# Early-fusion text and image block with latent attention and top-2 expert routing

A Trainium2 kernel in raw Bass, and a series of changes to it. Each change is traced through the code, then its result is given.

The kernel embeds 16 images of 36 patches and 128 text tokens each, working on them in 8 pairs, each as row groups of 128, 128 and 72 rows. The tensor engine does the products and transposes into the eight banks of `ps`, while the vector and scalar engines evacuate them and, with the pool engine, run the softmax and the layer norms and keep the rows in `h_all`, `xn_all` and `pre_all`. Later phases compute matrix exponentials of three generators by a Taylor sum and repeated squaring, scatter normalised rows to 48 slot tiles in `xg`, and run the experts over those tiles. Large buffers are carved out of one SBUF tensor, `arena`. Ordering between engines is explicit: producers increment named semaphores and consumers wait for counts, and the `Chain` helper does the same between dependent instructions of one engine.

## The inputs

The reference program's inputs, by name, type and shape:

~~~text
x: float32 [16, 3, 96, 96]
x_txt: int32 [16, 128]
L0_tok_W: float32 [768, 256]
L0_txt_w: float32 [8000, 256]
L0_attn_W_dq: float32 [128, 256]
L0_attn_W_uq: float32 [256, 128]
L0_attn_W_dkv: float32 [128, 256]
L0_attn_W_uk: float32 [256, 128]
L0_attn_W_uv: float32 [256, 128]
L0_attn_W_o: float32 [256, 256]
L0_ffn_ln_gamma: float32 [256]
L0_ffn_ln_beta: float32 [256]
L0_ffn_abel_w: float32 [256, 256]
L0_ffn_abel_b: float32 [256]
L0_ffn_moe_gate_w: float32 [256, 8]
L0_ffn_moe_gate_b: float32 [8]
L0_ffn_ew1: float32 [8, 256, 512]
L0_ffn_eb1: float32 [8, 512]
L0_ffn_ew2: float32 [8, 512, 256]
L0_ffn_eb2: float32 [8, 256]
L0_ffn_gens: float32 [3, 256, 256]
L0_ffn_gc_w: float32 [512, 1]
L0_ffn_gc_b: float32 [1]
~~~

## The kernel

This version passes the check below. Parts that the changes do not touch are left out, as marked.

~~~python
from contextlib import ExitStack
import concourse.bass as bass
from concourse import mybir
F32 = mybir.dt.float32
BF16 = mybir.dt.bfloat16
I32 = mybir.dt.int32
ACT = mybir.ActivationFunctionType
ALU = mybir.AluOpType
AX = mybir.AxisListType.X
RMAX = bass.bass_isa.ReduceOp.max
NB, NPATCH, NTXT = 16, 36, 128
NQ = NPATCH + NTXT
PAIRS = NB // 2
TP = 2 * NQ
PROWS = 2 * NPATCH
ROWS = (128, 128, PROWS)
TILES = 3 * PAIRS
D = 256
FC = 768 // 128
HEADS, HD = 16, 16
VW = HD + 1
VROW = HEADS * VW + 16
E, HID = 8, 512
SLOT_TILES = (2 * NB * NQ + E * 127) // 128
EPS = 1e-5
TERMS = 6
FACT = [1.0]
for _k in range(1, TERMS + 1):
    FACT.append(FACT[-1] * _k)
class Chain:
    def __init__(self, eng, sem):
        self.eng, self.sem, self.base, self.n = eng, sem, 0, 0
    def __call__(self, ins):
        ins.then_inc(self.sem, 1)
        self.n += 1
        self.eng.wait_ge(self.sem, self.base + self.n)
    def loop(self, base):
        self.base, self.n = base, 0
def early_fusion_program(nc, ins, out):
    ctx = ExitStack()
    with ctx:
        def sb(name, shape, dt=F32):
            return ctx.enter_context(nc.sbuf_tensor(name, shape, dt))
        def sem(name):
            return ctx.enter_context(nc.semaphore(name))
# ... lines 46 to 57 left out
        R = sb("R", [128, 2, D])
        AW = 29504
        arena = sb("arena", [128, AW])
        top = [0]
        def take(n, rows=128):
            a = top[0]
            top[0] += n
            assert top[0] <= AW, top[0]
            return arena[0:rows, a:a + n]
# ... lines 67 to 102 left out
        X = take(3 * 2 * D).rearrange("p (g k n) -> p g k n", g=3, k=2)
        XT = take(3 * 2 * D).rearrange("p (g k n) -> p g k n", g=3, k=2)
        EX = take(3 * 2 * D).rearrange("p (g k n) -> p g k n", g=3, k=2)
        EXT = take(3 * 2 * D).rearrange("p (g k n) -> p g k n", g=3, k=2)
# ... lines 107 to 115 left out
        G = [take(TILES * D).rearrange("p (t d) -> p t d", t=TILES) for _ in range(2)]
# ... lines 117 to 122 left out
        mv = sb("mv", [128, 3, 2])
        veps = sb("veps", [128, 3])
        lnv = sb("lnv", [128, 3])
        rstd = sb("rstd", [128, 3])
        nt1 = sb("nt1", [128, 3])
        nt2 = sb("nt2", [128, 3])
        carry = sb("carry", [128, 2])
        mx = sb("mx", [128, 4, 2])
        mxp = sb("mxp", [NPATCH, 4, 2])
        rec = sb("rec", [128, HEADS])
        ysum = sb("ysum", [128, D])
        em8 = sb("em8", [128, E])
        valid = sb("valid", [128, TILES])
        slot0 = sb("slot0", [128, SLOT_TILES])
        tri = sb("tri", [128, 128])
        ones = sb("ones", [128, 128])
        TE = [128, TILES, E]
# ... lines 140 to 151 left out
        ps = ctx.enter_context(nc.psum_tensor("ps", [128, 8, 512], F32))
        xg = nc.dram_tensor("xg", (SLOT_TILES * 128, D), F32, kind="Internal").ap()
        eod = nc.dram_tensor("eod", (SLOT_TILES * 128, D), F32, kind="Internal").ap()
        names = """ld_attn ld_ids ld_gens ld_ffn ld_exp ld_route gath0 gath pads
            prep_mm prep_cp cleared ones_set
            emb_mm emb_cp emb_tr emb_ev ln1_var ln1_rs x_ready x_tr xT_cp lat_mm lat_cp
            q_mm q_cp k_mm k_cp v_mm v_cp
            scores shifted probs p_tr pt_txt pt_patch pv yt
            y_tr y_ev ln2_var ln2_rs x2_ready ln3_var ln3_rs x3_ready xn_ready xn_tr xnT_cp ag_mm ag_ev
            h_res xn_kept
            dve_step act_step pool_step
            norm_part norm_all scale_ready x_scaled hr_mm hr_ev e_tr eT_cp sq_mm sq_ev sqT_mm sqT_cp fin_ready
            rmul rmul_ev
            rt_m rt_mm rt_ev slots_ready gap_ready gates sent
            tok_ld0 tok_ld1 tok_tr tokT_cp up_mm up_ev gelu hid_tr hidT_cp down_mm eo_ready eo_st0 eo_st1
            abel_done back0 back1 back2 mix m_tr mT_cp mr_mm mr_ev z_ready z_exp res_ready out_st0 out_st1 zdone""".split()
        S = {n: sem(n) for n in names}
        s = type("Sems", (), S)
        block = ctx.enter_context(nc.Block())
        def tile3(t3, expr, u):
            return t3[0:ROWS[u], bass.ds(3 * expr + u, 1), :].rearrange("p a d -> p (a d)")
        def pair_loop(eng, body):
            body(0, 0, True, False)
            with eng.Fori(0, (PAIRS - 2) // 2) as i:
                for u in range(2):
                    body(2 * i + (1 + u), (1 + u) % 2, False, False)
            body(PAIRS - 1, (PAIRS - 1) % 2, False, True)
        @block.sync
        def _(sp):
            sp.dma_start(ids[:], ins["ids"]).then_inc(s.ld_ids, 16)
            sp.dma_start(ident[:], ins["ident"]).then_inc(s.ld_attn, 16)
            sp.dma_start(patches, ins["patches"].rearrange("(c p) n -> p c n", p=128)).then_inc(s.ld_attn, 16)
            sp.dma_start(wtok, ins["wtok"].rearrange("(c p) n -> p c n", p=128)).then_inc(s.ld_attn, 16)
            for dst, name in ((p_uq, "uq"), (p_uk, "uk"), (p_uv, "uv"), (p_o, "o_t"), (wdq, "dq_t"),
                              (wdkv, "dkv_t"), (wag, "ag")):
                sp.dma_start(dst, ins[name].rearrange("(c p) n -> p c n", p=128)).then_inc(s.ld_attn, 16)
            for dst, name in ((p_dq, "dq_pad"), (wuq, "uq_pad"), (identb[:], "identb"), (maskb[:], "maskb")):
                sp.dma_start(dst, ins[name]).then_inc(s.ld_attn, 16)
            for dst, name in ((gam, "gamma"), (bet, "beta"), (agb, "ag_b"), (gcw, "gc_w"), (gcb, "gc_b")):
                sp.dma_start(dst[:], ins[name].partition_broadcast(128)).then_inc(s.ld_ffn, 16)
            for dst, name in ((valid, "valid"), (tri, "tri"), (em8, "em8"), (slot0, "slot0")):
                sp.dma_start(dst[:], ins[name]).then_inc(s.ld_route, 16)
            sp.wait_ge(s.cleared, 1)
            zero = xn_all[:, :, :]
            for c in range(SLOT_TILES // TILES):
                sp.dma_start(xg[c * TILES * 128:(c + 1) * TILES * 128, :].rearrange("(t p) d -> p t d", p=128),
                             zero).then_inc(s.pads, 16)
            sp.wait_ge(s.ag_ev, PAIRS)
            sp.wait_ge(s.xn_kept, PAIRS)
            sp.dma_start(X, ins["gens"].rearrange("g (k p) n -> p g k n", p=128)).then_inc(s.ld_gens, 16)
            sp.dma_start(XT, ins["gens_t"].rearrange("g (k p) n -> p g k n", p=128)).then_inc(s.ld_gens, 16)
            for e in range(E):
                sp.dma_start(w1[:, e, :].rearrange("p (k n) -> p k n", k=2),
                             ins["ew1"][e].rearrange("(k p) n -> p k n", p=128)).then_inc(s.ld_exp, 16)
                sp.dma_start(w2[:, e, :].rearrange("p (k n) -> p k n", k=4),
                             ins["ew2"][e].rearrange("(k p) n -> p k n", p=128)).then_inc(s.ld_exp, 16)
            sp.dma_start(eb1.rearrange("p e n -> p (e n)"),
                         ins["eb1"].rearrange("e n -> (e n)").partition_broadcast(128)).then_inc(s.ld_exp, 16)
            sp.dma_start(eb2.rearrange("p e n -> p (e n)"),
                         ins["eb2"].rearrange("e n -> (e n)").partition_broadcast(128)).then_inc(s.ld_exp, 16)
            sp.wait_ge(s.sent, 16 * 2 * TILES)
            sp.wait_ge(s.fin_ready, 2)
            with sp.Fori(0, SLOT_TILES // 2) as i:
                for p, ld in ((0, s.tok_ld0), (1, s.tok_ld1)):
                    t = 2 * i + p
                    sp.wait_ge(s.tok_tr, t - 1 if p else t)
                    sp.dma_start(tok[p], xg[bass.ds(t * 128, 128), :]).then_inc(ld, 16)
            with sp.Fori(0, PAIRS // 2) as i:
                for p, st in ((0, s.out_st0), (1, s.out_st1)):
                    j = 2 * i + p
                    sp.wait_ge(s.res_ready, j + 1)
                    for u in range(2):
                        b = 2 * j + u
                        sp.dma_start(out[bass.ds(b, 1), NPATCH:NQ, :].rearrange("b n d -> (b n) d"),
                                     res[p][:, u, :]).then_inc(st, 16)
                        sp.dma_start(out[bass.ds(b, 1), 0:NPATCH, :].rearrange("b n d -> (b n) d"),
                                     res[p][NPATCH * u:NPATCH * (u + 1), 2, :]).then_inc(st, 16)
            sp.wait_ge(s.out_st0, 64 * PAIRS // 2)
            sp.wait_ge(s.out_st1, 64 * PAIRS // 2)
        @block.gpsimd
        def _(pool):
# ... lines 233 to 235 left out
            for b in range(NB):
                pool.indirect_dma_start(
                    out=h_all[:, 3 * (b // 2) + b % 2, :], out_offset=None, in_=ins["txt_w"],
                    in_offset=bass.IndirectOffsetOnAxis(ap=ids[:, b:b + 1], axis=0),
                ).then_inc(s.gath0 if b < 2 else s.gath, 16)
            pool.memset(pre_all[:], 0.0)
            pool.memset(mv[:], 1.0)
# ... lines 243 to 249 left out
            pool.wait_ge(s.ld_ffn, 80)
            pool.wait_ge(s.pads, 16 * (SLOT_TILES // TILES))
            def finish_rows(c):
                pool.wait_ge(s.x2_ready, c + 1)
# ... lines 254 to 264 left out
                for u in range(3):
                    ins_ = pool.tensor_copy(tile3(xn_all, c, u), xnw[0:ROWS[u], u, :])
                ins_.then_inc(s.xn_kept, 1)
            with pool.Fori(0, PAIRS) as c:
                step.loop(c)
                finish_rows(c)
            pool.wait_ge(s.norm_part, 1)
            pool.partition_all_reduce(rows[:, 7:8], rows[:, 6:7], 128, RMAX).then_inc(s.norm_all, 1)
            pool.wait_ge(s.slots_ready, 1)
            for t in range(TILES):
                n = ROWS[t % 3]
                for k in range(2):
                    pool.indirect_dma_start(
                        out=xg, out_offset=bass.IndirectOffsetOnAxis(ap=slots[k][0:n, t:t + 1], axis=0),
                        in_=xn_all[0:n, t, :], in_offset=None).then_inc(s.sent, 16)
            pool.wait_ge(s.eo_st0, 16 * SLOT_TILES // 2)
            pool.wait_ge(s.eo_st1, 16 * SLOT_TILES // 2)
            pool.wait_ge(s.down_mm, SLOT_TILES)
            for t in range(TILES):
                n = ROWS[t % 3]
# ... lines 285 to 290 left out
        def _(pe):
            def acc(o, pairs):
                for n, (a, b) in enumerate(pairs):
                    last = pe.matmul(o, a, b, start=(n == 0), stop=(n == len(pairs) - 1))
                return last
# ... lines 296 to 298 left out
            pe.wait_ge(s.prep_cp, 1)
            pe.matmul(ps[:, 6, :], p_g, p_dq, start=True, stop=True).then_inc(s.prep_mm, 1)
            pe.wait_ge(s.prep_cp, 3)
            def embed(a):
                for m in range(2):
                    last = acc(ps[:, 4, m * PROWS:(m + 1) * PROWS],
                               [(wtok[:, c, m * 128:(m + 1) * 128], patches[:, c, bass.ds(a * PROWS, PROWS)])
                                for c in range(FC)])
                last.then_inc(s.emb_mm, 1)
                pe.wait_ge(s.emb_cp, a + 1)
                for m in range(2):
                    last = pe.transpose(ps[0:PROWS, 5, m * 128:(m + 1) * 128], embT[:, m, :], ident[:])
                last.then_inc(s.emb_tr, 1)
            def turn_x(a):
                pe.wait_ge(s.x_ready, a + 1)
                for c in range(2):
                    for u, at in ((2, 0), (0, PROWS), (1, PROWS + 128)):
                        n = ROWS[u]
                        last = pe.transpose(ps[:, 4 + c, at:at + n], xw[0:n, u, c * 128:(c + 1) * 128],
                                            ident[0:n, 0:n])
                last.then_inc(s.x_tr, 1)
            def latents(a):
                pe.wait_ge(s.xT_cp, a + 1)
                acc(ps[:, 4, 0:TP], [(wdq[:, c, :], xT[:, c, :]) for c in range(2)])
                acc(ps[:, 5, 0:TP], [(wdkv[:, c, :], xT[:, c, :]) for c in range(2)]).then_inc(s.lat_mm, 1)
            def queries_keys_values(a):
# ... lines 325 to 338 left out
                for b in range(2):
                    at = b * NQ
                    pe.matmul(ps[:, 4, b * D:(b + 1) * D], lat[:, 1, at + NPATCH:at + NQ], ve, start=True, stop=True)
                    last = pe.matmul(ps[0:NPATCH, 5, b * D:(b + 1) * D], lat[:, 1, at:at + NPATCH], ve,
                                     start=True, stop=True)
                last.then_inc(s.v_mm, 1)
            def score(n, p, b, half):
                pe.wait_ge(s.shifted, n)
                for i in range(4):
                    pe.matmul(ps[:, i, 0:2 * NQ + 2 * NPATCH], identb[:], maskb[:], start=True, stop=False,
                              skip_group_check=True)
                at = b * NQ
                for gg in range(2):
                    g = 2 * half + gg
                    for i in range(4):
                        r = slice(32 * i, 32 * i + 32)
                        pe.matmul(ps[:, i, gg * NQ:(gg + 1) * NQ], qT[p][r, g, at + NPATCH:at + NQ],
                                  kT[p][r, g, at:at + NQ], start=False, stop=True, skip_group_check=True)
                for gg in range(2):
                    g = 2 * half + gg
                    for i in range(4):
                        r = slice(32 * i, 32 * i + 32)
                        o = 2 * NQ + gg * NPATCH
                        last = pe.matmul(ps[0:NPATCH, i, o:o + NPATCH], qT[p][r, g, at:at + NPATCH],
                                         kT[p][r, g, at:at + NPATCH], start=False, stop=True, skip_group_check=True)
                last.then_inc(s.scores, 1)
            def turn_probs(q, gp, rp):
                for i in range(4):
                    pe.transpose(ps[:, 4, i * NTXT:(i + 1) * NTXT], Pt[rp][:, i, gp, NPATCH:NQ], ident[:])
                for i in range(4):
                    pe.transpose(ps[0:NPATCH, 5, i * NTXT:(i + 1) * NTXT], Pt[rp][:, i, gp, 0:NPATCH], ident[:])
                for i in range(4):
                    last = pe.transpose(ps[0:NPATCH, 6 + gp, i * NPATCH:(i + 1) * NPATCH], Pp[rp][:, i, gp, :],
                                        ident[0:NPATCH, 0:NPATCH])
                last.then_inc(s.p_tr, 1)
            def weigh_values(q, gp, p, b, g):
                pe.wait_ge(s.pt_txt, q + 1)
                pe.wait_ge(s.pt_patch, q + 1)
                for i in range(4):
                    h = 4 * g + i
                    pe.matmul(ps[32 * i:32 * i + 32, 6 + gp, NPATCH:NQ], Vt[p][:, b, VW * h:VW * h + 32],
                              PTt[gp][:, i, :], start=True, stop=False, skip_group_check=True)
                for i in range(4):
                    h = 4 * g + i
                    last = pe.matmul(ps[32 * i:32 * i + 32, 6 + gp, 0:NQ], Vp[p][0:NPATCH, b, VW * h:VW * h + 32],
                                     PTp[gp][:, i, :], start=False, stop=True, skip_group_check=True)
                last.then_inc(s.pv, 1)
            def turn_y(c, p):
                for u, at in ((0, PROWS), (1, PROWS + 128), (2, 0)):
                    for g in range(4):
                        last = pe.transpose(ps[0:ROWS[u], 4 + u, g * 128:(g + 1) * 128],
                                            yTs[p][:, g, at:at + ROWS[u]], ident[:])
                last.then_inc(s.y_tr, 1)
            def turn_xn(c):
                pe.wait_ge(s.xn_ready, c + 1)
                for k in range(2):
                    for u, at in ((2, 0), (0, PROWS), (1, PROWS + 128)):
                        n = ROWS[u]
                        last = pe.transpose(ps[:, 6 + k, at:at + n], xnw[0:n, u, k * 128:(k + 1) * 128],
                                            ident[0:n, 0:n])
                last.then_inc(s.xn_tr, 1)
            def abel_and_gate(c, first_free):
                pe.wait_ge(s.xnT_cp, c + 1)
                for u, at, bank in ((0, PROWS, 6), (1, PROWS + 128, 7), (2, 0, 5)):
                    n = ROWS[u]
                    last = acc(ps[0:n, bank, 0:D + E], [(xnT[:, k, at:at + n], wag[:, k, :]) for k in range(2)])
                last.then_inc(s.ag_mm, 1)
            def round_(j, k, par, first, last):
# ... lines 407 to 429 left out
                if k == 3:
# ... lines 431 to 435 left out
                        if not first:
                            pe.wait_ge(s.xnT_cp, c + 1)
                        queries_keys_values(a)
                        pe.wait_ge(s.k_cp, 2 * a + 2)
                        pe.wait_ge(s.v_cp, a + 1)
                    if not first:
                        abel_and_gate(c, None)
                if not no_prev:
                    if k == 0 and not last:
                        pe.wait_ge(s.emb_ev, a + 1)
                    if k == 1 and not first:
                        pe.wait_ge(s.y_ev, c + 1)
                    if k == 2 and not last:
                        pe.wait_ge(s.xT_cp, a + 1)
                    if k == 3 and not first:
# ... lines 451 to 462 left out
            def pair(j, par, first, last):
                for k in range(4):
                    round_(j, k, par, first, last)
# ... lines 466 to 471 left out
            for gp in range(2):
                pe.wait_ge(s.pt_txt, q + gp)
                pe.wait_ge(s.pt_patch, q + gp)
                turn_probs(q + gp, gp, 1)
                weigh_values(q + gp, gp, lp, 1, 2 + gp)
            pe.wait_ge(s.yt, q + 2)
            turn_y(PAIRS - 1, lp)
            turn_xn(PAIRS - 1)
            pe.wait_ge(s.y_ev, PAIRS)
            abel_and_gate(PAIRS - 1, None)
            pe.wait_ge(s.ag_ev, PAIRS)
            def product(bank, lhsT, rhs):
                for m in range(2):
                    last = acc(ps[:, bank, m * D:(m + 1) * D],
                               [(lhsT[:, k, m * 128:(m + 1) * 128], rhs[:, k, :]) for k in range(2)])
                return last
            def turn(bank, src):
                for a in range(2):
                    for b in range(2):
                        last = pe.transpose(ps[:, bank, a * D + b * 128:a * D + (b + 1) * 128],
                                            src[:, b, a * 128:(a + 1) * 128], ident[:])
                return last
            pe.wait_ge(s.rt_m, 1)
            ms = msum[:, :, :].rearrange("p t e -> p (t e)")
            pe.matmul(ps[:, 6, 0:TILES * E], tri[:], ms, start=True, stop=True)
            pe.matmul(ps[:, 7, 0:TILES * E], ones[:], ms, start=True, stop=True).then_inc(s.rt_mm, 1)
            pe.wait_ge(s.x_scaled, 1)
            for d in range(TERMS - 1):
                for g in range(3):
                    if d:
                        pe.wait_ge(s.hr_ev, 3 * (d - 1) + g + 1)
                    product(g, XT[:, g], EX[:, g]).then_inc(s.hr_mm, 1)
            for g in range(3):
                pe.wait_ge(s.hr_ev, 3 * (TERMS - 2) + g + 1)
                turn(3 + g, EX[:, g]).then_inc(s.e_tr, 1)
            pe.wait_ge(s.eT_cp, 3)
            squarings = pe.value_load(expo[0:1, 1:2], min_val=1, max_val=126)
            with pe.Fori(0, squarings) as i:
                for g in range(3):
                    pe.wait_ge(s.sqT_cp, 3 * i)
                    product(g, EXT[:, g], EX[:, g]).then_inc(s.sq_mm, 1)
                for g in range(3):
                    pe.wait_ge(s.sq_ev, 3 * i + g + 1)
                    turn(3 + g, EX[:, g]).then_inc(s.sqT_mm, 1)
            pe.wait_ge(s.fin_ready, 1)
            product(0, EXT[:, 1], EX[:, 2]).then_inc(s.rmul, 1)
            pe.wait_ge(s.rmul_ev, 1)
            product(1, EXT[:, 0], EX[:, 1]).then_inc(s.rmul, 1)
            pe.wait_ge(s.ld_exp, 16 * (2 * E + 2))
            pe.wait_ge(s.fin_ready, 2)
            def in_tile(ldcount, t, p):
                pe.wait_ge((s.tok_ld0, s.tok_ld1)[p], ldcount)
                pe.wait_ge(s.tokT_cp, t)
                for c in range(2):
                    last = pe.transpose(ps[:, 0, c * 128:(c + 1) * 128], tok[p][:, c * 128:(c + 1) * 128], ident[:])
                last.then_inc(s.tok_tr, 1)
            def up(t, p):
                e = pe.value_load(exi[0:1, bass.ds(t, 1)], min_val=0, max_val=E - 1)
                pe.wait_ge(s.tokT_cp, t + 1)
                if not (isinstance(t, int) and t < 2):
                    pe.wait_ge(s.up_ev, t - 1)
                for k in range(2):
                    w = w1[:, bass.ds(e, 1), k * HID:(k + 1) * HID].rearrange("p a n -> p (a n)")
                    last = pe.matmul(ps[:, 1 + p, :], tokT[p][:, k, :], w, start=(k == 0), stop=(k == 1))
                last.then_inc(s.up_mm, 1)
                return e
            def turn_hid(t, p):
                pe.wait_ge(s.gelu, t + 1)
                pe.wait_ge(s.hidT_cp, t)
                for c in range(4):
                    last = pe.transpose(ps[:, 3, c * 128:(c + 1) * 128], hid[p][:, c * 128:(c + 1) * 128], ident[:])
                last.then_inc(s.hid_tr, 1)
            def down(t, p, peeled):
                e = pe.value_load(exi[0:1, bass.ds(t, 1)], min_val=0, max_val=E - 1)
                pe.wait_ge(s.hidT_cp, t + 1)
                if not peeled:
                    pe.wait_ge(s.eo_ready, t - 1)
                for k in range(4):
                    w = w2[:, bass.ds(e, 1), k * D:(k + 1) * D].rearrange("p a n -> p (a n)")
                    last = pe.matmul(ps[:, 4 + p, 0:D], hidT[p][:, k, :], w, start=(k == 0), stop=(k == 3))
                last.then_inc(s.down_mm, 1)
# ... lines 553 to 599 left out
        def _(act):
            step = Chain(act, s.act_step)
            act.preload_act_table_set("natural_log_exp_and_others")
            def copy(o, i_):
                return act.activation(o, i_, ACT.Copy)
            def norm_scale(var_ready, rs_ready, a, ch):
                act.wait_ge(var_ready, a + 1)
                ch(act.activation(lnv[:], veps[:], ACT.Ln))
                act.activation(rstd[:], lnv[:], ACT.Exp, scale=-0.5).then_inc(rs_ready, 1)
            def embed(a):
                act.wait_ge(s.emb_mm, a + 1)
                copy(embT, ps[:, 4, 0:2 * PROWS].rearrange("p (c n) -> p c n", c=2)).then_inc(s.emb_cp, 1)
            def x_out(a):
                act.wait_ge(s.x_tr, a + 1)
                dst = xT.rearrange("p c (b n) -> p c b n", b=2)
                copy(dst[:, :, :, 0:NPATCH],
                     ps[:, 4:6, 0:PROWS].rearrange("p c (b n) -> p c b n", b=2))
                copy(dst[:, :, :, NPATCH:NQ],
                     ps[:, 4:6, PROWS:TP].rearrange("p c (b n) -> p c b n", b=2)).then_inc(s.xT_cp, 1)
            def lat_out(a):
                act.wait_ge(s.lat_mm, a + 1)
                copy(lat, ps[:, 4:6, 0:TP]).then_inc(s.lat_cp, 1)
            def q_out(a, p):
                for half in range(2):
                    act.wait_ge(s.q_mm, 2 * a + half + 1)
                    copy(qT[p][:, 2 * half:2 * half + 2, :], ps[:, 4 + 2 * half:6 + 2 * half, 0:TP]).then_inc(s.q_cp, 1)
            def v_out(a, p):
                act.wait_ge(s.v_mm, a + 1)
                copy(Vt[p][:, :, 0:HEADS * VW].rearrange("p b (h d) -> p b h d", d=VW)[:, :, :, 0:HD],
                     ps[:, 4, :].rearrange("p (b h d) -> p b h d", b=2, d=HD))
                copy(Vp[p][0:NPATCH, :, 0:HEADS * VW].rearrange("p b (h d) -> p b h d", d=VW)[:, :, :, 0:HD],
                     ps[0:NPATCH, 5, :].rearrange("p (b h d) -> p b h d", b=2, d=HD)).then_inc(s.v_cp, 1)
            def probs(n, rp):
                act.wait_ge(s.shifted, n + 1)
                act.activation(Pt[rp], Pt[rp], ACT.Exp, scale=0.25)
                act.activation(Pp[rp], Pp[rp], ACT.Exp, scale=0.25).then_inc(s.probs, 1)
            def pt_out(q, gp):
                act.wait_ge(s.p_tr, q + 1)
                copy(PTt[gp], ps[:, 4, :].rearrange("p (i n) -> p i n", i=4)).then_inc(s.pt_txt, 1)
            def y_out(q, gp, p, b, g):
                act.wait_ge(s.pv, q + 1)
                copy(yTs[p][:, g, b * NPATCH:(b + 1) * NPATCH], ps[:, 6 + gp, 0:NPATCH])
                copy(yTs[p][:, g, PROWS + b * 128:PROWS + (b + 1) * 128],
                     ps[:, 6 + gp, NPATCH:NQ]).then_inc(s.yt, 1)
            act.wait_ge(s.ones_set, 1)
            embed(0)
# ... lines 646 to 650 left out
            def round_(j, k, par, first, last):
# ... lines 652 to 667 left out
                if k == 3:
                    if not last:
                        lat_out(a)
                    if not first:
                        act.wait_ge(s.xn_tr, c + 1)
                        copy(xnT, ps[:, 6:8, 0:TP]).then_inc(s.xnT_cp, 1)
                    if not last:
                        q_out(a, 1 - par)
# ... lines 676 to 682 left out
            def pair(j, par, first, last):
                if first:
                    step.loop(1)
                elif last:
                    step.loop(3 * (PAIRS - 1) - 1)
                else:
                    step.loop(3 * j - 1)
                for k in range(4):
                    round_(j, k, par, first, last)
                assert step.n == (1 if first else 2 if last else 3)
# ... lines 693 to 700 left out
            norm_scale(s.ln3_var, s.ln3_rs, c, step)
            act.wait_ge(s.xn_tr, c + 1)
            copy(xnT, ps[:, 6:8, 0:TP]).then_inc(s.xnT_cp, 1)
            act.wait_ge(s.gap_ready, 1)
            act.activation(wt2[:], m2[:], ACT.Exp).then_inc(s.gates, 1)
            for g in range(3):
                act.wait_ge(s.e_tr, g + 1)
                copy(EXT[:, g], ps[:, 3 + g, :].rearrange("p (k n) -> p k n", k=2)).then_inc(s.eT_cp, 1)
            squarings = act.value_load(expo[0:1, 1:2], min_val=1, max_val=126) if hasattr(act, "value_load") else None
            with act.Fori(0, squarings) as i:
                for g in range(3):
                    act.wait_ge(s.sqT_mm, 3 * i + g + 1)
                    copy(EXT[:, g], ps[:, 3 + g, :].rearrange("p (k n) -> p k n", k=2)).then_inc(s.sqT_cp, 1)
            act.wait_ge(s.ag_ev, PAIRS)
            act.activation(pre_all[:, :, 0:D], pre_all[:, :, 0:D], ACT.Gelu).then_inc(s.abel_done, 1)
            def tokT_out(t, p, peeled):
                act.wait_ge(s.tok_tr, t + 1)
                if not peeled:
                    act.wait_ge(s.up_mm, t - 1)
                copy(tokT[p], ps[:, 0, 0:D].rearrange("p (c n) -> p c n", c=2)).then_inc(s.tokT_cp, 1)
            def gelu(t, p, peeled):
                act.wait_ge(s.up_ev, t + 1)
                if not peeled:
                    act.wait_ge(s.hid_tr, t - 1)
                act.activation(hid[p], pre[p], ACT.Gelu).then_inc(s.gelu, 1)
            def hidT_out(t, p, peeled):
                act.wait_ge(s.hid_tr, t + 1)
                if not peeled:
                    act.wait_ge(s.down_mm, t - 1)
                copy(hidT[p], ps[:, 3, :].rearrange("p (c n) -> p c n", c=4)).then_inc(s.hidT_cp, 1)
            def store(t, p):
                act.wait_ge(s.eo_ready, t + 1)
                act.dma_start(eod[bass.ds(t * 128, 128), :], eo[p]).then_inc((s.eo_st0, s.eo_st1)[p], 16)
# ... lines 734 to 757 left out
            def rotated(j, p):
                act.wait_ge(s.m_tr, j + 1)
                copy(moeT[p], ps[:, 0:2, 0:TP]).then_inc(s.mT_cp, 1)
                act.wait_ge(s.z_ready, j + 1)
                act.activation(zg[:, 3 * p:3 * p + 3], zg[:, 3 * p:3 * p + 3], ACT.Exp, scale=-1.0).then_inc(s.z_exp, 1)
# ... lines 763 to 766 left out
        def _(dve):
# ... lines 768 to 770 left out
            dve.wait_ge(s.prep_mm, 2)
            dve.tensor_copy(ve, ps[:, 5, 0:D]).then_inc(s.prep_cp, 1)
            dve.wait_ge(s.prep_mm, 3)
            dve.tensor_copy(ket, ps[:, 6, :]).then_inc(s.prep_cp, 1)
            dve.wait_ge(s.ones_set, 1)
            def spread(src, var_ready):
                dve.memset(carry[:, 0:1], 0.0)
                for u in range(3):
                    last = dve.bn_stats(stats[0:ROWS[u], u, :], src(u))
                step(last)
                dve.memset(carry[:, 1:2], 0.0)
                for u in range(3):
                    last = dve.bn_aggr(mv[0:ROWS[u], u, :], stats[0:ROWS[u], u, :])
                step(last)
                dve.tensor_scalar(veps[:], mv[:, :, 1], EPS, None, ALU.add).then_inc(var_ready, 1)
            def refine(rs_ready, a):
                dve.wait_ge(rs_ready, a + 1)
                step(dve.scalar_tensor_tensor(out=nt1[:], in0=rstd[:], scalar=-0.5, in1=rstd[:], op0=ALU.mult, op1=ALU.mult))
                step(dve.tensor_tensor(nt2[:], nt1[:], veps[:], ALU.mult))
                step(dve.scalar_tensor_tensor(out=rstd[:], in0=nt2[:], scalar=1.5, in1=rstd[:], op0=ALU.add, op1=ALU.mult))
            def normalise(dst, src):
                for u in range(3):
                    n = ROWS[u]
                    last = dve.tensor_scalar(dst[0:n, u, :], src(u), mv[0:n, u, 0:1], rstd[0:n, u:u + 1],
                                             ALU.subtract, ALU.mult)
                return last
            def embed(a):
                dve.wait_ge(s.emb_tr, a + 1)
                dve.tensor_copy(tile3(h_all, a, 2), ps[0:PROWS, 5, 0:D]).then_inc(s.emb_ev, 1)
                dve.wait_ge(s.emb_ev, a + 1)
                spread(lambda u: tile3(h_all, a, u), s.ln1_var)
                refine(s.ln1_rs, a)
                normalise(xw, lambda u: tile3(h_all, a, u)).then_inc(s.x_ready, 1)
            def k_out(a, p):
                for half in range(2):
                    dve.wait_ge(s.k_mm, 2 * a + half + 1)
                    dve.tensor_copy(kT[p][:, 2 * half:2 * half + 2, :], ps[:, 4 + 2 * half:6 + 2 * half, 0:TP]).then_inc(s.k_cp, 1)
            def shift(n, rp):
                dve.wait_ge(s.scores, n + 1)
                st = ps[:, 0:4, 0:2 * NQ].rearrange("p i (g n) -> p i g n", g=2)
                sp_ = ps[0:NPATCH, 0:4, 2 * NQ:2 * NQ + 2 * NPATCH].rearrange("p i (g n) -> p i g n", g=2)
                dve.tensor_reduce(mx[:], st, AX, ALU.max)
                step(dve.tensor_reduce(mxp[:], sp_, AX, ALU.max))
                dve.tensor_tensor(Pt[rp], st, mx[:].unsqueeze(3).to_broadcast([128, 4, 2, NQ]), ALU.subtract)
                dve.tensor_tensor(Pp[rp], sp_, mxp[:].unsqueeze(3).to_broadcast([NPATCH, 4, 2, NPATCH]),
                                  ALU.subtract).then_inc(s.shifted, 1)
            def pt_out(q, gp):
                dve.wait_ge(s.p_tr, q + 1)
                dve.tensor_copy(PTp[gp][:, :, NPATCH:NQ], ps[0:NPATCH, 5, :].rearrange("p (i n) -> p i n", i=4))
                dve.tensor_copy(PTp[gp][:, :, 0:NPATCH],
                                ps[0:NPATCH, 6 + gp, 0:4 * NPATCH].rearrange("p (i n) -> p i n", i=4)).then_inc(s.pt_patch, 1)
            def add_attention(c):
                dve.wait_ge(s.y_tr, c + 1)
# ... lines 824 to 838 left out
            def second_norm(c):
                dve.wait_ge(s.x2_ready, c + 1)
                spread(lambda u: x2w[0:ROWS[u], u, :], s.ln3_var)
                refine(s.ln3_rs, c)
                dve.wait_ge(s.h_res, c + 1)
                normalise(x2w, lambda u: x2w[0:ROWS[u], u, :]).then_inc(s.x3_ready, 1)
            def ag_out(c):
                dve.wait_ge(s.ag_mm, c + 1)
                for u, bank in ((0, 6), (1, 7), (2, 5)):
                    n = ROWS[u]
                    last = dve.tensor_tensor(tile3(pre_all, c, u), ps[0:n, bank, 0:D + E], agb[0:n, :], ALU.add)
                last.then_inc(s.ag_ev, 1)
# ... lines 851 to 853 left out
            def round_(j, k, par, first, last):
# ... lines 855 to 858 left out
                if k == 0 and not last:
                    if first:
                        dve.wait_ge(s.gath, 16 * (NB - 2))
                        dve.wait_ge(s.ld_ffn, 80)
                    embed(a)
# ... lines 864 to 875 left out
            A_STEPS, C_STEPS = 5, 8 + 5 + 5
            PER = A_STEPS + C_STEPS + 4
# ... lines 878 to 896 left out
            dve.wait_ge(s.ld_route, 64)
            dve.wait_ge(s.ag_ev, PAIRS)
            logits = pre_all[:, :, D:D + E]
            def bt(x):
                return x[:].unsqueeze(2).to_broadcast(TE)
            def be(x):
                return x[:].unsqueeze(1).to_broadcast(TE)
            def first_best(src, m, e, oh):
                step(dve.tensor_reduce(m[:], src, AX, ALU.max))
                step(dve.tensor_tensor(r2[:], src, bt(m), ALU.is_equal))
                step(dve.tensor_tensor(r2[:], r2[:], be(em8), ALU.mult))
                step(dve.tensor_reduce(e[:], r2[:], AX, ALU.min))
                step(dve.tensor_tensor(oh[:], bt(e), be(em8), ALU.is_equal))
# ... lines 910 to 943 left out
            CE = [128, SLOT_TILES, E - 1]
# ... lines 945 to 953 left out
            step(dve.tensor_reduce(rows[:, 0:6].rearrange("p (g k) -> p g k", g=3), X, AX, ALU.add,
                                   apply_absolute_value=True))
            dve.tensor_reduce(rows[:, 6:7], rows[:, 0:6], AX, ALU.max).then_inc(s.norm_part, 1)
            dve.wait_ge(s.norm_all, 1)
            step(dve.tensor_scalar(expo[:, 0:1], rows[:, 7:8].bitcast(I32), 23, None, ALU.logical_shift_right))
            step(dve.tensor_scalar(expo[:, 1:2], expo[:, 0:1], -124, 1, ALU.add, ALU.max))
# ... lines 960 to 969 left out
            for g in range(3):
                last = dve.scalar_tensor_tensor(out=EX[:, g], in0=ident2, scalar=1.0 / FACT[TERMS - 1], in1=EX[:, g],
                                                op0=ALU.mult, op1=ALU.add)
            last.then_inc(s.x_scaled, 1)
            for d in range(TERMS - 1):
                for g in range(3):
                    dve.wait_ge(s.hr_mm, 3 * d + g + 1)
                    src_ = ps[:, g, :].rearrange("p (k n) -> p k n", k=2)
                    if d < TERMS - 2:
                        ins_ = dve.scalar_tensor_tensor(out=EX[:, g], in0=ident2, scalar=1.0 / FACT[TERMS - 2 - d],
                                                        in1=src_, op0=ALU.mult, op1=ALU.add)
                    else:
                        ins_ = dve.tensor_copy(EX[:, g], src_)
                    ins_.then_inc(s.hr_ev, 1)
            squarings = dve.value_load(expo[0:1, 1:2], min_val=1, max_val=126)
            dve.wait_ge(s.hr_ev, 3 * (TERMS - 1))
            with dve.Fori(0, squarings) as i:
                for g in range(3):
                    dve.wait_ge(s.sq_mm, 3 * i + g + 1)
                    dve.wait_ge(s.sqT_mm, 3 * i)
                    dve.scalar_tensor_tensor(out=EX[:, g], in0=EX[:, g], scalar=2.0,
                                             in1=ps[:, g, :].rearrange("p (k n) -> p k n", k=2),
                                             op0=ALU.mult, op1=ALU.add).then_inc(s.sq_ev, 1)
                dve.wait_ge(s.sq_ev, 3 * i + 3)
            dve.wait_ge(s.sqT_cp, 3 * squarings)
            for g in range(3):
                dve.tensor_tensor(EX[:, g], EX[:, g], ident2, ALU.add)
                last = dve.tensor_tensor(EXT[:, g], EXT[:, g], ident2, ALU.add)
            last.then_inc(s.fin_ready, 1)
            dve.wait_ge(s.rmul, 1)
            dve.tensor_copy(EX[:, 1], ps[:, 0, :].rearrange("p (k n) -> p k n", k=2)).then_inc(s.rmul_ev, 1)
            dve.wait_ge(s.rmul, 2)
            dve.tensor_copy(R[:], ps[:, 1, :].rearrange("p (k n) -> p k n", k=2)).then_inc(s.fin_ready, 1)
            dve.wait_ge(s.abel_done, 1)
            dve.wait_ge(s.fin_ready, 2)
            for t in range(TILES):
                step(dve.tensor_tensor_reduce(ysum[:], pre_all[:, t, 0:D], gcw[:, 0:D], 1.0, 0.0, ALU.mult, ALU.add,
                                              zab[:, t:t + 1]))
            def up_out(t, p, peeled):
                e = dve.value_load(exi[0:1, bass.ds(t, 1)], min_val=0, max_val=E - 1)
                dve.wait_ge(s.up_mm, t + 1)
                if not peeled:
                    dve.wait_ge(s.gelu, t - 1)
                dve.tensor_tensor(pre[p], ps[:, 1 + p, :], eb1[:, bass.ds(e, 1), :].rearrange("p a n -> p (a n)"),
                                  ALU.add).then_inc(s.up_ev, 1)
            def down_out(t, p, stored):
                e = dve.value_load(exi[0:1, bass.ds(t, 1)], min_val=0, max_val=E - 1)
                dve.wait_ge(s.down_mm, t + 1)
                if stored is not None:
                    dve.wait_ge((s.eo_st0, s.eo_st1)[p], stored)
                dve.tensor_tensor(eo[p], ps[:, 4 + p, 0:D], eb2[:, bass.ds(e, 1), :].rearrange("p a n -> p (a n)"),
                                  ALU.add).then_inc(s.eo_ready, 1)
# ... lines 1022 to 1038 left out
            def mix(j, p, b0):
# ... lines 1040 to 1061 left out
                step(dve.tensor_tensor(z3, zmo[:, 0:3], zab[:, bass.ds(3 * j, 3)], ALU.add))
                dve.tensor_scalar(z3, z3, gcb[:, 0:1], None, ALU.add).then_inc(s.z_ready, 1)
                for u in range(3):
                    n = ROWS[u]
# ... lines 1066 to 1078 left out
            MIX_STEPS = 8
# ... lines 1080 to 1090 left out
def kernel(**inputs):
    import numpy as np
    import ml_dtypes
    import concourse.bacc as bacc
    from concourse.bass_utils import run_bass_kernel_spmd as run
    f = {k: np.asarray(v) for k, v in inputs.items()}
    c = np.ascontiguousarray
    def head_columns(w):
        o = np.zeros((w.shape[0], HEADS, 32), w.dtype)
        o[:, :, 0:HD] = w.reshape(w.shape[0], HEADS, HD)
        return o.reshape(w.shape[0], HEADS * 32)
    pat = f["x"].reshape(NB, 3, 6, 16, 6, 16).transpose(0, 1, 3, 5, 2, 4).reshape(NB, NPATCH, 768)
    pat = pat.transpose(2, 0, 1).reshape(768, NB * NPATCH)
    order = np.arange(128)
    mask = np.zeros((128, 2 * NQ + 2 * NPATCH), np.float32)
    low = np.float32(-1e30)
    later = order[None, :] > order[:, None]
    for g in range(2):
        mask[:, g * NQ + NPATCH:(g + 1) * NQ][later] = low
        mask[0:NPATCH, 2 * NQ + g * NPATCH:2 * NQ + (g + 1) * NPATCH][later[0:NPATCH, 0:NPATCH]] = low
    arrays = {
        "patches": c(pat), "ids": c(f["x_txt"].T), "wtok": f["L0_tok_W"], "txt_w": f["L0_txt_w"],
# ... lines 1113 to 1125 left out
        "em8": np.tile(np.arange(E, dtype=np.float32) - 8, (128, 1)),
        "slot0": np.tile(128 * np.arange(SLOT_TILES, dtype=np.float32), (128, 1)),
    }
    nc = bacc.Bacc("TRN2", target_bir_lowering=False, num_devices=1)
    ins = {k: nc.dram_tensor("in_" + k, a.shape, mybir.dt.from_np(a.dtype), kind="ExternalInput").ap()
           for k, a in arrays.items()}
    out = nc.dram_tensor("out", (NB, NQ, D), F32, kind="ExternalOutput").ap()
# ... lines 1133 to 1136 left out
~~~

## The check

Each version is built for the chip and then run in the instruction-level simulator with its race detector on. The run must end, and the outputs must be finite and agree with the reference within bounds. A version can fail by a data race (a PSUM bank conflict among them), a semaphore race, a deadlock, NaN or inf, wrong values, a read of memory that it has not written, or a refusal by the build. The simulator fills memory that was never written with NaN and refuses most reads of bytes that still belong to an earlier tile.

## Change 1, to the kernel above

~~~diff
--- before.py
+++ after.py
@@ -778,7 +778,6 @@
                 for u in range(3):
                     last = dve.bn_stats(stats[0:ROWS[u], u, :], src(u))
                 step(last)
-                dve.memset(carry[:, 1:2], 0.0)
                 for u in range(3):
                     last = dve.bn_aggr(mv[0:ROWS[u], u, :], stats[0:ROWS[u], u, :])
                 step(last)
~~~

The change drops the `dve.memset` of `carry[:, 1:2]` that `spread` issued between its `bn_stats` and `bn_aggr` loops, leaving `step(last)` between them. Two things are to be checked: whether all three `bn_stats` writes to `stats` are complete before the first `bn_aggr` reads them, and whether `mv` is overwritten only after the previous `normalise` has finished reading it.

The three `bn_stats` run on the vector engine, each writing its own `stats[0:ROWS[u], u, :]`. `step(last)` puts an increment on the third and makes the same engine wait for `self.base + self.n`. The Trainium skill's page "PSUM — Partial Sum Buffer" states that the vector queue is strict FIFO and that an increment attached to an engine instruction fires on its completion. The wait therefore covers all three writes before the first `bn_aggr` reads. The removed `memset` had no `then_inc` and never went through `step`, so the counts stay at two in `spread` and three in `refine`.

`normalise` reads `mv[0:n, u, 0:1]` in three `tensor_scalar` instructions on the same queue. The next `bn_aggr` belongs to a later `spread` and stands behind that call's `step(last)`. That wait needs the third `bn_stats`, which is queued after `normalise`, to be complete, so `mv` has been read. In `spread`, `refine` and `normalise` no remaining instruction takes `carry[:, 1:2]` as an operand, so the statistics are unchanged.

Verdict: it passes the check.

Result: the version passed the check.

## Change 2, to the kernel above

~~~diff
--- before.py
+++ after.py
@@ -1,4 +1,5 @@
 from contextlib import ExitStack
+from types import SimpleNamespace
 import concourse.bass as bass
 from concourse import mybir
 F32 = mybir.dt.float32
@@ -160,14 +161,16 @@
             y_tr y_ev ln2_var ln2_rs x2_ready ln3_var ln3_rs x3_ready xn_ready xn_tr xnT_cp ag_mm ag_ev
             h_res xn_kept
             dve_step act_step pool_step
-            norm_part norm_all scale_ready x_scaled hr_mm hr_ev e_tr eT_cp sq_mm sq_ev sqT_mm sqT_cp fin_ready
+            norm_part norm_all scale_ready x_scaled hr_mm hr_ev sq_mm sq_ev sqT_mm sqT_cp fin_ready
             rmul rmul_ev
             rt_m rt_mm rt_ev slots_ready gap_ready gates sent
             tok_ld0 tok_ld1 tok_tr tokT_cp up_mm up_ev gelu hid_tr hidT_cp down_mm eo_ready eo_st0 eo_st1
             abel_done back0 back1 back2 mix m_tr mT_cp mr_mm mr_ev z_ready z_exp res_ready out_st0 out_st1 zdone""".split()
-        S = {n: sem(n) for n in names}
-        s = type("Sems", (), S)
+        s = SimpleNamespace(**{n: sem(n) for n in names})
         block = ctx.enter_context(nc.Block())
+        def after(eng, sem_, count):
+            if not (isinstance(count, int) and count <= 0):
+                eng.wait_ge(sem_, count)
         def tile3(t3, expr, u):
             return t3[0:ROWS[u], bass.ds(3 * expr + u, 1), :].rearrange("p a d -> p (a d)")
         def pair_loop(eng, body):
@@ -211,10 +214,12 @@
                          ins["eb2"].rearrange("e n -> (e n)").partition_broadcast(128)).then_inc(s.ld_exp, 16)
             sp.wait_ge(s.sent, 16 * 2 * TILES)
             sp.wait_ge(s.fin_ready, 2)
-            with sp.Fori(0, SLOT_TILES // 2) as i:
+            sp.dma_start(tok[0], xg[0:128, :]).then_inc(s.tok_ld0, 16)
+            sp.dma_start(tok[1], xg[128:256, :]).then_inc(s.tok_ld1, 16)
+            with sp.Fori(0, SLOT_TILES // 2 - 1) as i:
                 for p, ld in ((0, s.tok_ld0), (1, s.tok_ld1)):
-                    t = 2 * i + p
-                    sp.wait_ge(s.tok_tr, t - 1 if p else t)
+                    t = 2 * i + (2 + p)
+                    sp.wait_ge(s.tok_tr, t - 1)
                     sp.dma_start(tok[p], xg[bass.ds(t * 128, 128), :]).then_inc(ld, 16)
             with sp.Fori(0, PAIRS // 2) as i:
                 for p, st in ((0, s.out_st0), (1, s.out_st1)):
@@ -343,7 +348,7 @@
                                      start=True, stop=True)
                 last.then_inc(s.v_mm, 1)
             def score(n, p, b, half):
-                pe.wait_ge(s.shifted, n)
+                after(pe, s.shifted, n)
                 for i in range(4):
                     pe.matmul(ps[:, i, 0:2 * NQ + 2 * NPATCH], identb[:], maskb[:], start=True, stop=False,
                               skip_group_check=True)
@@ -397,7 +402,7 @@
                         last = pe.transpose(ps[:, 6 + k, at:at + n], xnw[0:n, u, k * 128:(k + 1) * 128],
                                             ident[0:n, 0:n])
                 last.then_inc(s.xn_tr, 1)
-            def abel_and_gate(c, first_free):
+            def abel_and_gate(c):
                 pe.wait_ge(s.xnT_cp, c + 1)
                 for u, at, bank in ((0, PROWS, 6), (1, PROWS + 128, 7), (2, 0, 5)):
                     n = ROWS[u]
@@ -439,7 +444,7 @@
                         pe.wait_ge(s.k_cp, 2 * a + 2)
                         pe.wait_ge(s.v_cp, a + 1)
                     if not first:
-                        abel_and_gate(c, None)
+                        abel_and_gate(c)
                 if not no_prev:
                     if k == 0 and not last:
                         pe.wait_ge(s.emb_ev, a + 1)
@@ -478,7 +483,7 @@
             turn_y(PAIRS - 1, lp)
             turn_xn(PAIRS - 1)
             pe.wait_ge(s.y_ev, PAIRS)
-            abel_and_gate(PAIRS - 1, None)
+            abel_and_gate(PAIRS - 1)
             pe.wait_ge(s.ag_ev, PAIRS)
             def product(bank, lhsT, rhs):
                 for m in range(2):
@@ -503,12 +508,11 @@
                     product(g, XT[:, g], EX[:, g]).then_inc(s.hr_mm, 1)
             for g in range(3):
                 pe.wait_ge(s.hr_ev, 3 * (TERMS - 2) + g + 1)
-                turn(3 + g, EX[:, g]).then_inc(s.e_tr, 1)
-            pe.wait_ge(s.eT_cp, 3)
+                turn(3 + g, EX[:, g]).then_inc(s.sqT_mm, 1)
             squarings = pe.value_load(expo[0:1, 1:2], min_val=1, max_val=126)
             with pe.Fori(0, squarings) as i:
                 for g in range(3):
-                    pe.wait_ge(s.sqT_cp, 3 * i)
+                    pe.wait_ge(s.sqT_cp, 3 * i + 3)
                     product(g, EXT[:, g], EX[:, g]).then_inc(s.sq_mm, 1)
                 for g in range(3):
                     pe.wait_ge(s.sq_ev, 3 * i + g + 1)
@@ -521,7 +525,7 @@
             pe.wait_ge(s.fin_ready, 2)
             def in_tile(ldcount, t, p):
                 pe.wait_ge((s.tok_ld0, s.tok_ld1)[p], ldcount)
-                pe.wait_ge(s.tokT_cp, t)
+                after(pe, s.tokT_cp, t)
                 for c in range(2):
                     last = pe.transpose(ps[:, 0, c * 128:(c + 1) * 128], tok[p][:, c * 128:(c + 1) * 128], ident[:])
                 last.then_inc(s.tok_tr, 1)
@@ -537,7 +541,7 @@
                 return e
             def turn_hid(t, p):
                 pe.wait_ge(s.gelu, t + 1)
-                pe.wait_ge(s.hidT_cp, t)
+                after(pe, s.hidT_cp, t)
                 for c in range(4):
                     last = pe.transpose(ps[:, 3, c * 128:(c + 1) * 128], hid[p][:, c * 128:(c + 1) * 128], ident[:])
                 last.then_inc(s.hid_tr, 1)
@@ -704,12 +708,12 @@
             act.wait_ge(s.gap_ready, 1)
             act.activation(wt2[:], m2[:], ACT.Exp).then_inc(s.gates, 1)
             for g in range(3):
-                act.wait_ge(s.e_tr, g + 1)
-                copy(EXT[:, g], ps[:, 3 + g, :].rearrange("p (k n) -> p k n", k=2)).then_inc(s.eT_cp, 1)
-            squarings = act.value_load(expo[0:1, 1:2], min_val=1, max_val=126) if hasattr(act, "value_load") else None
+                act.wait_ge(s.sqT_mm, g + 1)
+                copy(EXT[:, g], ps[:, 3 + g, :].rearrange("p (k n) -> p k n", k=2)).then_inc(s.sqT_cp, 1)
+            squarings = act.value_load(expo[0:1, 1:2], min_val=1, max_val=126)
             with act.Fori(0, squarings) as i:
                 for g in range(3):
-                    act.wait_ge(s.sqT_mm, 3 * i + g + 1)
+                    act.wait_ge(s.sqT_mm, 3 * i + (g + 4))
                     copy(EXT[:, g], ps[:, 3 + g, :].rearrange("p (k n) -> p k n", k=2)).then_inc(s.sqT_cp, 1)
             act.wait_ge(s.ag_ev, PAIRS)
             act.activation(pre_all[:, :, 0:D], pre_all[:, :, 0:D], ACT.Gelu).then_inc(s.abel_done, 1)
~~~

The change peels the first two `tok` loads, folds `e_tr` and `eT_cp` into `sqT_mm` and `sqT_cp`, skips zero-count waits and tidies some Python. Two things are to be checked: whether each `tok[p]` is reloaded only after the transpose of the tile it held, and whether every wait on `sqT_mm` and `sqT_cp`, the vector engine's included, counts the three initial increments.

The peeled loads bring tiles 0 and 1; 23 trips of two bring tiles 2 to 47. Tile t enters the buffer that held tile t - 2, and `sp.wait_ge(s.tok_tr, t - 1)` needs the transposes of tiles 0 to t - 2. That place holds.

Three `turn` calls and three copies now raise `sqT_mm` and `sqT_cp` before the loop. The tensor engine's `3 * i + 3` and the scalar engine's `3 * i + (g + 4)` count them. The vector engine's `dve.wait_ge(s.sqT_mm, 3 * i)` does not, but its `sq_mm` wait covers trip i - 1's turns, because the Trainium skill's page "TensorE: Matmul & The Clock Gate" has MATMULs complete in program order.

After the loop stands `dve.wait_ge(s.sqT_cp, 3 * squarings)`. The initial copies and all trips but the last give 3 + 3(`squarings` - 1), exactly that count, reached before the last trip's products. Its `turn(3 + g, EX[:, g])` may still be reading `EX[:, 0]` when the vector engine adds `ident2` into it. The `EXT` addition shares the gap, but the `EX` write is issued first.

Verdict: it fails with a data race.

Result: the version failed with a data race.

~~~text
RaceCondition: Single-core race (core 0)
WRITE(arena) without proper synchronization with prior op READ(arena) which is PE instruction #2636, but this WRITE is only synchronized with PE instructions through #2635.
Prior Instruction I-2352 :  PE Matmult wait:S[sq_ev]>=R[PE_tmp_2349] out=[dt.float32@ps_set+1536:[[4096, 128], [1, 128]]] in=[dt.float32@ident_set:[[128, 128], [1, 128]], dt.float32@arena_set+25600:[[29504, 128], [1, 128]]] start_tensor_calc=True stop_tensor_calc=True is_transpose=True tile_size=(128, 128) tile_position=(0, 0) 
Current Instruction I-4604 : DVE TensorTensor wait:S[sqT_cp]>=R[DVE_tmp_4601] out=[dt.float32@arena_set+25600:[[29504, 128], [1, 512]]] in=[dt.float32@arena_set+25600:[[29504, 128], [1, 512]], dt.float32@arena_set+28672:[[29504, 128], [1, 512]]] op=AluOpType.add 
~~~

## Change 3, to the kernel above

~~~diff
--- before.py
+++ after.py
@@ -1099,8 +1099,7 @@
         o = np.zeros((w.shape[0], HEADS, 32), w.dtype)
         o[:, :, 0:HD] = w.reshape(w.shape[0], HEADS, HD)
         return o.reshape(w.shape[0], HEADS * 32)
-    pat = f["x"].reshape(NB, 3, 6, 16, 6, 16).transpose(0, 1, 3, 5, 2, 4).reshape(NB, NPATCH, 768)
-    pat = pat.transpose(2, 0, 1).reshape(768, NB * NPATCH)
+    pat = f["x"].reshape(NB, 3, 6, 16, 6, 16).transpose(1, 3, 5, 0, 2, 4).reshape(768, NB * NPATCH)
     order = np.arange(128)
     mask = np.zeros((128, 2 * NQ + 2 * NPATCH), np.float32)
     low = np.float32(-1e30)
~~~

The change builds the host array `pat` with one transpose and one reshape in place of two of each. Two things are to be checked: whether each of the 768 rows of `pat` holds the same elements of `x` for every patch as the two-step form gave, and whether its columns keep the image-major order that `embed` slices from `patches` by `PROWS`.

The first reshape has axes (image b, colour, patch row, i, patch column, j). The two-step form moves them to (b, colour, i, j, patch row, patch column), and `reshape(NB, NPATCH, 768)` then cuts each image's 27648 values into 36 runs of 768. With q counting values in that order, `pat[k, 36b + n]` is value q = 768n + k. The one-step form makes (colour, i, j) the row, so the same entry is q = 36k + n. They agree only where 35k = 767n. Since 35 and 767 share no factor, that leaves k = n = 0 and k = 767, n = 35: two entries per image.

In both forms the column index is 36b + n, so `bass.ds(a * PROWS, PROWS)` still takes the 72 columns of images 2a and 2a + 1. The shape (768, 576) is unchanged too, so every load fits. But `embed` contracts each column with `wtok`, filled from the same `L0_tok_W`. A column now holds every 36th value instead of 768 consecutive ones, and every patch embedding comes out wrong.

Verdict: it gives wrong values.

Result: the version gave wrong values.

~~~text
output 0 (16, 164, 256): relative error 1.131e+00 (under 2e-2 is asked for); farthest at (2, 18, 39): 8.379873275756836 for -6.5523223876953125
~~~
